# A change to a kernel

A Trainium2 kernel in Tile. Each change is traced through the code before it is run; then its result is given, and at the end why.

## The inputs

From the reference program:

~~~python
kernel_name = 'mk_gnn_resnorm_d1_gnn_r8_3df9fb'
_drawn_inputs = setup_inputs
def setup_inputs(seed: int=0):
    np.random.seed(seed)
    _w = jnp.asarray
    def _rec_inputs():
        import jax
        import jax.numpy as jnp
        _gk = jax.random.key(seed)
        x = -0.0006008 + 1.001 * jax.random.normal(jax.random.fold_in(_gk, 1), (6250, 128), jnp.float32)
        src = jax.random.randint(jax.random.fold_in(_gk, 2), (100000,), 0, 6250, jnp.int32)
        dst = jax.random.randint(jax.random.fold_in(_gk, 3), (100000,), 0, 6250, jnp.int32)
        _o = jnp.argsort(dst, stable=True)
        src = src[_o]
        dst = dst[_o]
        edge_attr_128 = 0.000167468 + 1.0002 * jax.random.normal(jax.random.fold_in(_gk, 11), (100000, 128), jnp.float32)
        return (x, src, dst, edge_attr_128)
    x, src, dst, edge_attr_128 = _rec_inputs()
    def _L0_gnn_setup():
        import jax, jax.numpy as jnp
        import numpy as np
        N_NODES = 2500
        N_EDGES = 40000
        D = 128
        LN_EPS = 1e-05
        key = jax.random.key(seed)
        k1, k2, k3, k4 = jax.random.split(key, 4)
        x = jax.random.normal(k1, (N_NODES, D), dtype=jnp.float32)
        edge_index = jax.random.randint(k2, (2, N_EDGES), 0, N_NODES, dtype=jnp.int64)
        edge_attr = jax.random.normal(k3, (N_EDGES, D), dtype=jnp.float32)
        W = jax.random.normal(k4, (3 * D, D), dtype=jnp.float32) / np.sqrt(3 * D)
        b = jnp.zeros((D,), dtype=jnp.float32)
        gamma = jnp.ones((D,), dtype=jnp.float32)
        beta = jnp.zeros((D,), dtype=jnp.float32)
        return {'x': x, 'edge_index': edge_index, 'edge_attr': edge_attr, 'W': W, 'b': b, 'gamma': gamma, 'beta': beta}
    _L0_gnn_all = _L0_gnn_setup()
    _L0_gnn_in = {k: v for k, v in _L0_gnn_all.items() if k in ('W', 'b', 'gamma', 'beta')}
    del _L0_gnn_all
    return {'x': x, 'src': src, 'dst': dst, 'edge_attr_128': edge_attr_128, 'L0_gnn_W': _L0_gnn_in['W'], 'L0_gnn_b': _L0_gnn_in['b'], 'L0_gnn_gamma': _L0_gnn_in['gamma'], 'L0_gnn_beta': _L0_gnn_in['beta']}
def setup_inputs(seed=0):
    import zlib
    import numpy as np
    out = dict(_drawn_inputs(seed))
    spreads = {'L0_gnn_b': (0.0, 0.1), 'L0_gnn_gamma': (1.0, 0.2), 'L0_gnn_beta': (0.0, 0.1)}
    factors = {}
    for name, (base, spread) in spreads.items():
        noise = np.random.default_rng([zlib.crc32(name.encode()), seed]).standard_normal(out[name].shape)
        drawn = base * np.exp(spread * noise) if base else spread * noise
        out[name] = jnp.asarray(drawn.astype(out[name].dtype))
    for name, factor in factors.items():
        out[name] = (out[name] * factor).astype(out[name].dtype)
    return out
~~~

## The kernel

This version passes the check below. Parts that the changes do not touch are left out, as marked.

~~~python
from contextlib import ExitStack
import concourse.bass as bass
import concourse.tile as tile
from concourse import mybir
from concourse._compat import with_exitstack
from concourse.masks import make_identity
F32 = mybir.dt.float32
BF16 = mybir.dt.bfloat16
F16 = mybir.dt.float16
I32 = mybir.dt.int32
AF = mybir.ActivationFunctionType
ALU = mybir.AluOpType
AX = mybir.AxisListType
P = 128
D = 128
LN_EPS = 1e-5
N = 6250
E = 100000
TILES = 782
LAST = E - (TILES - 1) * P
NB, BN = 50, 125
RUN = 8
NPAD = 6400
PT = 4
WN = 42
TABLES = [(0, 512), (0, 1536), (0, NPAD)]
PIECES = 196
TABLE_FROM = [0, 13, 45, PIECES]
# ... lines 29 to 40 stand in the diff
FN = 4
PG = 7
PG_AT = 192
XG = 4
ROW = 132
ACW = 130
MAGIC = 12582912.0
BIG = 1.0e4
TINY = 1.0e-12
def first_tiles():
    out = [0]
    for n, _, _, _ in SPLITS:
# ... lines 53 to 58 stand in the diff
    return t.unsqueeze(2).to_broadcast([t.shape[0], t.shape[1], n])
def row_bc(t, n):
    return t.unsqueeze(1).to_broadcast([t.shape[0], n, t.shape[1]])
def flat(t):
    return t.rearrange("p t d -> p (t d)")
def fast_path(ctx, tc, io, bad_d, found):
    nc = tc.nc
    first_tile = first_tiles()
    const = ctx.enter_context(tc.tile_pool(name="const", bufs=1))
    dram = ctx.enter_context(tc.tile_pool(name="dram", bufs=1, space=bass.MemoryType.DRAM))
    psum = ctx.enter_context(tc.tile_pool(name="psum", bufs=1, space=bass.MemoryType.PSUM))
    xb_d = [dram.tile([3, hi - lo, D], BF16, name=f"xb_d{k}") for k, (lo, hi) in enumerate(TABLES)]
    written = mybir.DependencyInfo(mybir.DependencyClass.Sync, mybir.DependencyReason.DATA)
    done = []
    def pe(i, cost=1):
# ... lines 74 to 81 stand in the diff
    early = ExitStack()
    setup = early.enter_context(tc.tile_pool(name="setup", bufs=1))
    proj_pool = early.enter_context(tc.tile_pool(name="proj", bufs=2))
    xT_of = {}
    def load_x(g, k):
        xT = proj_pool.tile([P, XG * P], F32, name="xT", bufs=3)
        n = min(XG * P, (NPAD, TABLES[1][1])[k] - g * XG * P)
        nc.sync.dma_start(xT[:, :n], io[("xT", "xN")[k]][:, g * XG * P:g * XG * P + n])
        xT_of[g, k] = xT
    n0 = SPLITS[0][3][0]
    b_bc = const.tile([P, D], F32, name="b_bc")
    gamma_bc = const.tile([P, D], F32, name="gamma_bc")
    beta_bc = const.tile([P, D], F32, name="beta_bc")
    w3 = const.tile([P, 3, D], F32, name="w3")
    w_in = io["W"].rearrange("(k p) d -> p k d", p=P)
    src_i = setup.tile([P, TILES], I32, name="src_i")
    dst_i = setup.tile([HALF, 2, PT * P], I32, name="dst_i")
    base_i = setup.tile([1, PIECES], I32, name="base_i")
    dst0_i = setup.tile([1, BY_PE, PT * P], I32, name="dst0_i")
    DG = 2
    held = {}
    def edge_feats(q):
        t0 = q * PT
        g = min(DG, PIECES - q)
        eT = edge.tile([P, DG * PT * P], F32, name="eT", bufs=3)
        for n in ([(0, g)] if q else [(i, 1) for i in range(g)]):
            c0, c1 = n[0] * PT * P, min((n[0] + n[1]) * PT * P, (TILES - t0) * P)
# ... lines 109 to 118 left out
    nc.scalar.dma_start(gamma_r, dram_ap(io["gamma"], 0, [[D, 1], [1, D]]))
    nc.sync.dma_start(src_i[:, :n0], io["srcT"][:, :n0])
    nc.scalar.dma_start(dst0_i, dram_ap(io["dstC"], 0, [[BY_PE * PT * P, 1], [PT * P, BY_PE],
# ... lines 122 to 133 left out
    def late_loads():
        nc.scalar.dma_start(w3[:, 0, :], w_in[:, 0, :])
        for t, v in ((b_bc, io["b"]), (beta_bc, io["beta"]), (gamma_bc, io["gamma"])):
            nc.scalar.dma_start(t, dram_ap(v, 0, [[0, P], [1, D]]))
# ... lines 138 to 148 left out
    beside_t = psum.tile([P, 512], F32, name="beside")
    beside, counts = beside_t[:, :PG_AT], beside_t[:, PG_AT:]
    iota_p, zero_p, at = beside[:, 0:P], beside[:, P:P + 1], beside[:, P + 8:P + 8 + NB]
    part = const.tile([P, 1], F32, name="part")
    before = const.tile([P, P], BF16, name="before")
# ... lines 154 to 157 left out
    minus_h = const.tile([P, P], BF16, name="minus_h")
    spare = const.tile([P, TMAX], F32, name="spare")
    part_w = const.tile([P, 1], F32, name="part_w")
    over_w = const.tile([P, 2], F32, name="over_w")
    def constants():
        nc.vector.tensor_copy(iota_p, iota_i)
        nc.vector.tensor_copy(iota_row, iota_i)
        nc.vector.tensor_copy(part, part_i)
        nc.vector.memset(zero_p, 0.0)
        nc.vector.tensor_scalar(over_w[:, 0:1], part, WN - 0.5, float(WN), op0=ALU.is_gt,
                                op1=ALU.mult)
        nc.vector.tensor_scalar(over_w[:, 1:2], part, 2 * WN - 0.5, float(WN), op0=ALU.is_gt,
                                op1=ALU.mult)
        nc.vector.tensor_scalar(before, iota_row, part, None, op0=ALU.is_gt)
        nc.vector.tensor_tensor(part_w, part, over_w[:, 0:1], op=ALU.subtract)
        nc.vector.tensor_tensor(part_w, part_w, over_w[:, 1:2], op=ALU.subtract)
        nc.vector.tensor_copy(ident_h, ident)
        nc.vector.tensor_scalar(minus_h, ident, -1.0, None, op0=ALU.mult)
    def more_constants():
        nc.vector.tensor_copy(ident_f16, ident)
        nc.vector.tensor_scalar(minus_f16, ident, -1.0, None, op0=ALU.mult)
        nc.vector.tensor_scalar(twice_f16, ident, 2.0, None, op0=ALU.mult)
    empty = const.tile([P, RUN, ROW], F32, name="empty")
    none = const.tile([P, 2], F32, name="none")
    nc.vector.memset(none[:, 0:1], 0.0)
    nc.vector.memset(none[:, 1:2], 200.0)
    def clean():
# ... lines 185 to 195 stand in the diff
    wmean = const.tile([P, 4], F32, name="wmean")
    w = const.tile([P, 3, D], F32, name="w")
    bias = const.tile([P, D], F32, name="bias")
    sgn_r = const.tile([1, D], BF16, name="sgn_r")
    def signs():
        nc.vector.tensor_scalar(gamma_r, gamma_r, 0.0, 2.0, op0=ALU.is_ge, op1=ALU.mult)
        nc.vector.tensor_scalar(sgn_r, gamma_r, -1.0, None, op0=ALU.add)
        spread = psum.tile([P, 512], F32, name="pa")[:, :D]
        nc.tensor.matmul(spread, ones_h[0:1, :], sgn_r, start=True, stop=True)
        nc.scalar.copy(sgn, spread)
    def weights(j0, j1):
        nc.vector.tensor_reduce(wsum[:, j0:j1], w3[:, j0:j1, :], axis=AX.X, op=ALU.add)
        nc.vector.tensor_scalar(wmean[:, j0:j1], wsum[:, j0:j1], 1.0 / D, None, op0=ALU.mult)
        for j in range(j0, j1):
            nc.vector.scalar_tensor_tensor(w[:, j, :], w3[:, j, :], wmean[:, j:j + 1], sgn,
                                           op0=ALU.subtract, op1=ALU.mult)
    def biases():
        nc.vector.tensor_reduce(wsum[:, 3:4], b_bc.unsqueeze(1), axis=AX.X, op=ALU.add)
        nc.vector.tensor_scalar(wmean[:, 3:4], wsum[:, 3:4], 1.0 / D, None, op0=ALU.mult)
        nc.vector.scalar_tensor_tensor(bias, b_bc, wmean[:, 3:4], sgn, op0=ALU.subtract,
                                       op1=ALU.mult)
    bkt = const.tile([P, TILES], F32, name="bkt")
    bkt_h = const.tile([P, TILES], BF16, name="bkt_h")
    sloc = const.tile([P, TILES], F32, name="sloc")
    src_f = setup.tile([P, TILES], F32, name="src_f")
    def source_blocks(t0, t1, part=None):
        c = slice(t0, t1)
# ... lines 223 to 234 left out
    def source_places(t0, t1, c):
# ... lines 236 to 238 left out
        for s, (_, k, _, _) in enumerate(SPLITS):
# ... lines 240 to 244 left out
        if t1 == TILES:
            for p0 in range(LAST, P, 32):
                nc.vector.memset(bkt_h[p0:p0 + 32, TILES - 1:TILES], 99.0)
# ... lines 248 to 262 left out
    def windows():
        nc.scalar.copy(flat(dst_f), flat(dst_i))
# ... lines 265 to 268 left out
        nc.gpsimd.dma_start(drel_d.rearrange("(p h) e -> p (h e)", h=2), flat(drel))
# ... lines 270 to 297 left out
    xa = tabs.tile([P, NB, 3 * D], BF16, name="xa")
    acc = tabs.tile([P, NB, ACW], F32, name="acc")
    n_proj = [-(-NB // XG), TABLES[1][1] // (XG * P)]
    n_banks = 0
    def store_part(xb_t, i):
        nc.sync.dma_start(dram_ap(xb_d[0], i * TABLES[0][1] * D, [[XG * D, P], [1, XG * D]]),
                          flat(xb_t[:, i]))
    def project(g, k):
# ... lines 306 to 309 left out
        name = ("sel", "sel", "tr", "sel")[n_banks % 4]
        n_banks += 1
        ps = psum.tile([P, XG, P], F32, name=name, bufs=BANKS[name])
        for j in range(m):
            nc.tensor.matmul(ps[:, j, :], xT[:, j * P:(j + 1) * P], w[:, min(k, 1), :],
                             start=j == 0, stop=j == m - 1, skip_group_check=True)
        yield
        full = ps[:, :m, :]
        if k == 0:
            o = [xa[:, t0:t0 + m, i * D:(i + 1) * D] for i in range(3)]
# ... lines 320 to 324 left out
        for i in range(2):
# ... lines 326 to 329 left out
            nc.tensor.matmul(full, minus_h, o[i], start=False, stop=True, skip_group_check=True)
            yield
        if g == 0 and k == 1:
# ... lines 333 to 335 left out
            nc.sync.dma_start(
                dram_ap(xb_d[1], 0, [[XG * D, P], [TABLES[1][1] * D, 3], [1, XG * D]]),
# ... lines 338 to 341 left out
        if k == 1:
            n0 = g * XG * P
            for (lo, hi), t in zip(TABLES[:2], xb_d):
                if lo <= n0 < hi:
                    nc.sync.dma_start(
                        dram_ap(t, (n0 - lo) * D, [[XG * D, P], [(hi - lo) * D, 3], [1, XG * D]]),
                        xb_t.rearrange("p i t d -> p i (t d)"))
        if k == 2:
            nc.sync.dma_start(
                dram_ap(xb_d[2], t0 * D, [[NB * D, P], [NPAD * D, 3], [1, m * D]]),
                xb_t[:, :, :m, :].rearrange("p i t d -> p i (t d)"))
        yield
    room = [const.tile([P, NB], F32, name=f"room{s}") for s in range(len(SPLITS))]
# ... lines 355 to 357 left out
    def places(s, t0, T):
        cap = SPLITS[s][1] * P
# ... lines 360 to 365 left out
        early = t0 < SPLITS[0][3][0] + SPLITS[0][3][1]
        parts = [(0, NB)] if early else [(0, NB // 2), (NB // 2, NB)]
        for b0, b1 in parts:
            nc.vector.tensor_tensor(oh_v[:, b0:b1, :], row_bc(bkt_h[:, t0:t0 + T], b1 - b0),
                                    col_bc(iota_p[:, b0:b1], T), op=ALU.is_equal)
            yield
        for b0, b1 in parts:
            nc.vector.tensor_tensor_scan(flat(sc_v[:, b0:b1, :]), flat(oh_v[:, b0:b1, :]),
                                         zero_p.to_broadcast([P, (b1 - b0) * T]),
                                         sc_v[:, b0 - 1, T - 1:T] if b0 else 0.0,
# ... lines 376 to 387 left out
        nc.vector.tensor_tensor(at, room[s], ps[:, 0:NB], op=ALU.add)
        nc.vector.tensor_tensor(room[s], room[s], ps[:, NB:2 * NB], op=ALU.add)
        nc.vector.tensor_tensor(at, at, end[:, :NB], op=ALU.subtract)
        for b0, b1 in parts:
            nc.vector.tensor_tensor(far_v[:, b0:b1, :], oh_v[:, b0:b1, :],
                                    col_bc(at[:, b0:b1], T), op=ALU.mult)
            if not early:
                nc.scalar.activation(flat(sc_v[:, b0:b1, :]), flat(sc_v[:, b0:b1, :]), AF.Square)
# ... lines 396 to 404 left out
        else:
# ... lines 406 to 411 left out
            for k, (wt, v, back) in enumerate(terms):
                for b in range(0, NB, PG):
# ... lines 414 to 417 left out
                    nc.tensor.matmul(sums[:, skip:c1 - c0], wt, row,
                                     start=(k == 0 and b == 0),
                                     stop=(k == len(terms) - 1 and b + PG >= NB),
                                     skip_group_check=True)
# ... lines 422 to 441 left out
    def check_early():
        n = place_pool.tile([P, NB], F32, name="n_edges")
        nc.vector.tensor_scalar(n, room[0], SPLITS[0][2] - 0.5, None, op0=ALU.is_gt)
        nc.vector.tensor_reduce(bad[:, 4:5], n.unsqueeze(1), axis=AX.X, op=ALU.max)
    def check_room(s):
        for s, r in [(s, room[s])]:
            _, k, f, _ = SPLITS[s]
# ... lines 449 to 465 left out
    HS, HG = 9, 3
    hs_of = [const.tile([P, HG * PT, ROW], F32, name=f"hs{i}") for i in range(HS // HG)]
    for h in hs_of:
        nc.gpsimd.memset(h[:, :, D:ROW], 0.0)
# ... lines 470 to 475 left out
    def edge_loads(q):
# ... lines 477 to 483 left out
        if q >= BY_PE:
            c1 = g * PT * P
            nc.sync.dma_start(
                db[:, :c1], dram_ap(drel_d, t0 * P, [[0, P], [1, c1]]))
# ... lines 488 to 499 left out
    def edge_hot(q):
# ... lines 501 to 505 left out
        if q < BY_PE:
            db = psum.tile([P, PT * P], F32, name="sel", bufs=BANKS["sel"])
# ... lines 508 to 511 left out
    def edges(s, q):
# ... lines 513 to 517 left out
        hp = psum.tile([P, PT, P], F32, name="hp", bufs=2)
        for j in range(m):
            at = slice(j * P, (j + 1) * P)
            pe(nc.tensor.matmul(hp[:, j, :], eT[:, at], w[:, 2, :], start=j == 0, stop=False,
                                skip_group_check=True), 4)
        for j in range(m):
            at = slice(j * P, (j + 1) * P)
            pe(nc.tensor.matmul(hp[:, j, :], oh[:3 * WN, at], win[:3 * WN, :],
                                start=False, stop=j == m - 1, skip_group_check=True))
        held["hp", q] = hp
    def evict(s, q):
        t0 = q * PT
        m = min(PT, TILES - t0)
        hs, hp = hs_all[q % HS], held.pop(("hp", q))
        if q % HG == 0:
            fill(q, HG)
        nc.scalar.copy(hs[:, :m, 0:D], hp[:, :m, :])
# ... lines 535 to 537 left out
    def scatters(n, tied):
        total, seen, at = sum(c for _, c in done), 0, []
        for i, c in done:
            seen += c
            while len(at) < n and seen * n >= (len(at) + 1) * total:
                at.append(i)
        done.clear()
        for k, (s, q, j) in enumerate(waiting[:n]):
            t = q * PT + j
            parts = P if t < TILES - 1 else LAST
            i = nc.gpsimd.indirect_dma_start(
                out=sorted_d[s][:, :],
                out_offset=bass.IndirectOffsetOnAxis(ap=place_i[:parts, t:t + 1], axis=0),
                in_=hs_all[q % HS][:parts, j, :], in_offset=None,
            )
            if tied:
                tc.add_manual_dep(i.ins, at[k].name, written, reason="rows behind products")
            tc.declare_no_dep(i.ins, group=f"scatter{s}", reason="rows of different edges")
            tc.add_to_no_dep_group(f"scatter{s}", i.ins)
            if q < EARLY:
                tc.declare_no_dep(i.ins, group="clear", reason="see check_early")
                tc.add_to_no_dep_group("early", i.ins)
        del waiting[:n]
    late = {}
    def open_late():
        early.close()
        late["blk"] = ctx.enter_context(tc.tile_pool(name="blk", bufs=2))
        late["fin"] = ctx.enter_context(tc.tile_pool(name="fin", bufs=2))
        late["turn"] = 0
        late["msg"] = [late["blk"].tile([P, KMAX, ACW], F32, name=f"msg{i}", bufs=1)
                       for i in range(MS)]
        for m in late["msg"]:
            nc.vector.memset(m[:, :, D:ACW], 1.0)
# ... lines 571 to 577 stand in the diff
    beta2 = const.tile([P, D], F32, name="beta2")
    rg = const.tile([P, D], F32, name="rg")
    def cuts():
        t = beta2
        nc.vector.tensor_tensor(g2, gamma_bc, sgn, op=ALU.mult)
        nc.vector.tensor_scalar(t, g2, 1.0e-30, None, op0=ALU.max)
        nc.vector.reciprocal(rg, t)
        nc.vector.tensor_tensor(t, rg, beta_bc, op=ALU.mult)
        nc.vector.tensor_scalar(t, t, -1.0, BIG, op0=ALU.mult, op1=ALU.min)
        nc.vector.tensor_scalar(cut, t, -BIG, None, op0=ALU.max)
        nc.vector.tensor_scalar(t, t, BIG, None, op0=ALU.is_ge)
        nc.vector.scalar_tensor_tensor(t, g2, TINY, t, op0=ALU.is_lt, op1=ALU.max)
        nc.vector.tensor_reduce(bad[:, 5:6], t.unsqueeze(1), axis=AX.X, op=ALU.max)
    AB = 4
    n_xs = -(-NB // AB)
    def acc_load(i):
        b0, m = i * AB, min(AB, NB - i * AB)
        nc.sync.dma_start(acc[:, b0:b0 + m, 0:D],
                          io["xblk"][:, b0 * D:(b0 + m) * D].rearrange("p (b d) -> p b d", d=D))
    def acc_scale(i0, i1):
        if i0 == 0:
            nc.vector.memset(acc[:, :, D:ACW], 0.0)
            late["rg"] = psum.tile([P, PT, P], F32, name="sel", bufs=BANKS["sel"])[:, 0, :]
            nc.vector.tensor_copy(late["rg"], rg)
        for i in range(i0, i1):
            b0, m = i * AB, min(AB, NB - i * AB)
# ... lines 604 to 627 stand in the diff
            self.ohe = blk.tile([P, KMAX, P], F32, name="ohe", bufs=4)
            nc.vector.tensor_tensor(self.ohe[:, :k, :],
                                    self.hl[:, :k, D:D + 1].to_broadcast([P, k, P]),
                                    row_bc(iota_p, k), op=ALU.is_equal)
        def turn(self):
            self.ohn = late["blk"].tile([P, KMAX, P], BF16, name="ohn", bufs=2)
            half = self.ohe.bitcast(BF16)
            for j0, m in [(0, self.k)]:
                tr = psum.tile([P, PT, P], F32, name="tr", bufs=BANKS["tr"]).bitcast(BF16)
                tr = tr.rearrange("p t (h d) -> p (t h) d", h=2)
                for j in range(m):
                    pe(nc.tensor.transpose(tr[:, j, :], half[:, j0 + j, 1::2], ident_h))
                self.tr = tr
        def turned(self):
            nc.scalar.copy(self.ohn[:, :self.k, :], self.tr[:, :self.k, :])
        def seed(self, g):
            j0, m = self.groups[g]
            self.sel[g] = psum.tile([P, PT, P], F32, name="sel", bufs=BANKS["sel"])
            nc.scalar.copy(self.sel[g][:, :m, :], self.hl[:, j0:j0 + m, 0:D])
        def pick(self, g):
            j0, m = self.groups[g]
            if g in self.sel:
                sel = self.sel[g]
            else:
                name = "hp" if (g + self.p * len(self.groups)) % 2 else "sel"
                sel = psum.tile([P, PT, P], F32, name=name, bufs=BANKS[name])
                nc.tensor.matmul(sel[:, :m, :], ident, self.hl[:, j0:j0 + m, 0:D], start=True,
# ... lines 655 to 665 stand in the diff
            sq = blk.tile([P, PT, P], F32, name="sq")
            for j in range(m):
                nc.scalar.activation(sq[:, j, :], self.sel[g][:, j, :], AF.Square,
                                     accum_out=ss[:, j:j + 1])
            std = blk.tile([P, PT], F32, name="std", bufs=4)
            nc.scalar.activation(std[:, :m], ss[:, :m], AF.Sqrt, bias=eps, scale=1.0 / D)
            self.std[g] = std
        def root(self, g):
            m = self.groups[g][1]
            self.rstd[g] = late["blk"].tile([P, PT], F32, name="rstd", bufs=4)
            nc.vector.reciprocal(self.rstd[g][:, :m], self.std[g][:, :m])
        def scale(self, g):
            j0, m = self.groups[g]
            rstd = self.rstd[g]
            for j in range(m):
                nc.vector.scalar_tensor_tensor(self.msg[:, j0 + j, 0:D], self.sel[g][:, j, :],
                                               rstd[:, j:j + 1], cut, op0=ALU.mult, op1=ALU.max)
        def sums(self, i=0):
            k = self.kp
# ... lines 685 to 694 stand in the diff
                                    op=ALU.add)
    beta_p = counts[:, 0:D]
    def beta_row():
        nc.vector.tensor_copy(beta_p, beta_bc)
# ... lines 699 to 714 stand in the diff
            nc.vector.tensor_tensor(self.ohe[:, :k, :],
                                    self.hl[:, :k, D:D + 1].to_broadcast([P, k, P]),
                                    row_bc(iota_p, k), op=ALU.is_equal)
        def turn(self):
            self.ohn = late["blk"].tile([P, KMAX, P], BF16, name="ohn", bufs=2)
            half = self.ohe.bitcast(BF16)
            tr = psum.tile([P, PT, P], F32, name="tr", bufs=BANKS["tr"]).bitcast(BF16)
            self.tr = tr.rearrange("p t (h d) -> p (t h) d", h=2)
            for j in range(self.k):
                nc.tensor.transpose(self.tr[:, j, :], half[:, j, 1::2], ident_h)
        def turned(self):
            nc.scalar.copy(self.ohn[:, :self.k, :], self.tr[:, :self.k, :])
        def seed(self, g, engine):
            j0, m = g * self.kp, self.kp
            name = "hp" if (self.p0 + g) % 4 == 3 else "sel"
            sel = psum.tile([P, PT, P], F32, name=name, bufs=BANKS[name])
            if engine is nc.scalar:
                nc.scalar.copy(sel[:, :m, :], self.hl[:, j0:j0 + m, 0:D])
            else:
                nc.tensor.matmul(sel[:, :m, :], ident, self.hl[:, j0:j0 + m, 0:D], start=True,
                                 stop=False, skip_group_check=True)
            self.sel[g] = sel
        def pick(self, g, engine=None):
            j0, m = g * self.kp, self.kp
# ... lines 739 to 749 stand in the diff
            for g in range(self.n):
                sq = blk.tile([P, PT, P], F32, name="sq")
                for j in range(self.kp):
                    jj = g * self.kp + j
                    nc.scalar.activation(sq[:, j, :], self.sel[g][:, j, :], AF.Square,
                                         accum_out=ss[:, jj:jj + 1])
            self.std = blk.tile([P, KMAX], F32, name="std8", bufs=3)
            nc.scalar.activation(self.std[:, :self.k], ss[:, :self.k], AF.Sqrt, bias=eps,
                                 scale=1.0 / D)
        def root(self):
            self.rstd = late["blk"].tile([P, KMAX], F32, name="rstd8", bufs=3)
            nc.vector.reciprocal(self.rstd[:, :self.k], self.std[:, :self.k])
            self.msg = late["msg"][late["turn"] % MS]
            late["turn"] += 1
        def scale(self, g):
            for j in range(self.kp):
                jj = g * self.kp + j
                nc.vector.scalar_tensor_tensor(self.msg[:, jj, 0:D], self.sel[g][:, j, :],
                                               self.rstd[:, jj:jj + 1], cut, op0=ALU.mult,
                                               op1=ALU.max)
        def sums(self, g):
            if (self.p0 + g) % 2:
                pa_t = psum.tile([P, PT, P], F32, name="hp", bufs=BANKS["hp"])
                pa = flat(pa_t)
            else:
# ... lines 775 to 784 stand in the diff
            nc.vector.tensor_tensor(acc[:, b:b + 2, :], acc[:, b:b + 2, :], self.pa[g],
                                    op=ALU.add)
        def begin(self, engine):
            b0, m = self.b0, self.m
            y = late["fin"].tile([P, FN, D], F32, name="y", bufs=4)
            self.y = y[:, :m, :]
            engine.tensor_tensor(self.y, acc[:, b0:b0 + m, 0:D], row_bc(g2, m), op=ALU.mult)
        def stats(self):
            self.total = late["fin"].tile([P, FN], F32, name="total", bufs=4)
            for j in range(self.m):
                nc.vector.scalar_tensor_tensor(self.y[:, j, :], beta_p,
                                               acc[:, self.b0 + j, D:D + 1], self.y[:, j, :],
                                               op0=ALU.mult, op1=ALU.add,
                                               accum_out=self.total[:, j:j + 1])
        def var(self):
            fin = late["fin"]
            fsq = late["blk"].tile([P, PT, P], F32, name="sq")
            var = fin.tile([P, FN], F32, name="var", bufs=2)
            for j in range(self.m):
                nc.scalar.activation(fsq[:, j, :], self.y[:, j, :], AF.Square, scale=-float(D),
                                     bias=self.total[:, j:j + 1], accum_out=var[:, j:j + 1])
            self.fstd = fin.tile([P, FN], F32, name="fstd", bufs=3)
            nc.scalar.activation(self.fstd[:, :self.m], var[:, :self.m], AF.Sqrt, bias=eps,
                                 scale=1.0 / D ** 3)
        def norm(self):
            fin, m = late["fin"], self.m
            self.frstd = fin.tile([P, FN], F32, name="frstd", bufs=3)
            nc.vector.reciprocal(self.frstd[:, :m], self.fstd[:, :m])
            self.shift = fin.tile([P, FN], F32, name="shift", bufs=3)
            nc.vector.scalar_tensor_tensor(self.shift[:, :m], self.total[:, :m], -1.0 / D,
                                           self.frstd[:, :m], op0=ALU.mult, op1=ALU.mult)
        def end(self, last=None):
# ... lines 817 to 829 left out
            nc.sync.dma_start(io["out"][:, self.b0 * D:(self.b0 + m) * D], flat(y))
    n_split = len(SPLITS)
    def run(g, n=1):
        for _ in range(n):
# ... lines 834 to 836 left out
    for s in range(n_split):
        t = first_tile[s]
        for T in SPLITS[s][3]:
# ... lines 840 to 846 left out
    def warm_up(n):
        for _ in range(n):
            ps = psum.tile([P, PT, P], F32, name="hp", bufs=2)
            nc.tensor.matmul(flat(ps), ones_h, row_bc(ones_h, PT), start=True, stop=True)
# ... lines 851 to 899 left out
    for n, (want, g, T, s) in enumerate(pieces):
# ... lines 901 to 919 left out
    for s in range(n_split - 1):
        n = 0 if SPLITS[s][1] > 2 else TWINS if s == n_split - 2 else NB // 4
# ... lines 922 to 949 left out
    def work(n):
        nonlocal n_steps
        for _ in range(n):
# ... lines 953 to 975 left out
    def clear_pairs(s, n):
        for p0 in range(cleared[s], min(cleared[s] + n, NB // 2)):
            i = clear(s, p0, 1, nc.sync)
# ... lines 979 to 981 left out
            cleared[s] = p0 + 1
    ahead = 3
    for s, (n_tiles, _, _, _) in enumerate(SPLITS):
        p0, p1 = first_tile[s] // PT, -(-first_tile[s + 1] // PT)
        slots = p1 - p0
        for i in range(slots):
            q = p0 + i
# ... lines 989 to 1028 left out
    units = [Unit(sum(sizes[:i]), n) for i, n in enumerate(sizes)]
    n = len(units)
    late["turn"] = len(pairs)
    def at(i):
        return 0 <= i < n
    def tail(i):
        u = lambda j: units[i + j]
        if at(i - 1):
            u(-1).root()
            u(-1).scale(0)
        if at(i):
            u(0).pick(0)
        if at(i - 1) and u(-1).n > 1:
            u(-1).scale(1)
        if at(i):
            if u(0).n > 1:
                u(0).pick(1, nc.scalar if i <= 3 else None)
        if at(i + 2):
            u(2).ones()
            if at(i + 4):
                u(4).load()
        if at(i - 3):
            u(-3).var()
        if at(i + 1):
            u(1).turn()
        if at(i):
            u(0).square()
        if at(i + 1):
            u(1).turned()
        if at(i - 1):
            for g in range(u(-1).n):
                u(-1).sums(g)
                u(-1).add(g)
            u(-1).begin(nc.gpsimd)
        if at(i - 2):
            u(-2).stats()
        if at(i - 3):
            u(-3).norm()
            u(-3).end()
    n_tail = 4 * (len(pairs) - 1) + LEAD + 4
    work(n_tail - n_steps)
    for i in range(3):
        units[i].load()
    work(3)
    units[0].ones()
    units[3].load()
    work(1)
    units[0].turn()
    work(1)
    units[0].turned()
    work(1)
    units[0].pick(0, nc.scalar)
    units[1].ones()
    work(2)
    units[1].turn()
    units[0].square()
    work(n_tail + 11 - n_steps)
    assert not steps_at and not others and all(cleared[s] == NB // 2 for s in cleared)
    units[2].ones()
    units[4].load()
    units[1].turned()
    for i in range(1, n - 1):
        tail(i)
    tc.no_sync_barrier()
    tc.mark_branch_hint_location("general", "LikelyTaken", engines=(
        mybir.EngineType.PE, mybir.EngineType.DVE, mybir.EngineType.Activation,
        mybir.EngineType.Pool, mybir.EngineType.SP))
    a, b, c, d = units[-4:]
    assert c.n == d.n == 1
    c.root()
    c.scale(0)
    d.pick(0)
    d.square()
    a.var()
    c.sums(0)
    d.root()
    d.scale(0)
    d.sums(0)
    c.add(0)
    c.begin(nc.gpsimd)
    a.norm()
    a.end()
    b.stats()
    b.var()
    d.add(0)
    d.begin(nc.vector)
    d.stats()
    d.var()
    c.stats()
    c.var()
    for u in (b, d, c):
        u.norm()
        u.end(nc.scalar if u is d else nc.vector)
    order.close()
@with_exitstack
def gnn_resnorm_kernel(ctx, tc, io):
    nc = tc.nc
    keep = ctx.enter_context(tc.tile_pool(name="keep", bufs=1))
    bad_t = keep.tile([1, 1], I32, name="bad_t")
    with ExitStack() as inner:
        found = []
        fast_path(inner, tc, io, bad_t, found)
    with tc.If(found[0] > 0, preferred_fallthrough_block=True, label="general"):
        with ExitStack() as inner:
            general_path(inner, tc, io)
G_CHUNK = 16
G_GROUP = 4
G_NODES = 8
def general_path(ctx, tc, io):
    nc = tc.nc
    src, dst, ea = io["src"], io["dst"], io["ea"]
    n_rows = -(-(N + P) // P) * P
    zrows = n_rows // P
    const = ctx.enter_context(tc.tile_pool(name="g_const", bufs=1))
    dram = ctx.enter_context(tc.tile_pool(name="g_dram", bufs=1, space=bass.MemoryType.DRAM))
    psum = ctx.enter_context(tc.tile_pool(name="g_psum", bufs=2, space=bass.MemoryType.PSUM))
    xa_d = dram.tile([N, D], F32, name="g_xa_d")
    xb_d = dram.tile([N, D], F32, name="g_xb_d")
    tables = [dram.tile([n_rows, D], F32, name=f"g_acc{k}") for k in range(G_GROUP)]
    groups = [(b0, min(G_NODES, NB - b0)) for b0 in range(0, NB, G_NODES)]
    def by_block(t, b0, n):
        return dram_ap(t, b0 * D, [[NB * D, BN], [D, n], [1, D]])
    x_sb = const.tile([P, NB, D], F32, name="g_x_sb")
    nc.sync.dma_start(flat(x_sb), io["xblk"])
# ... lines 1153 to 1161 left out
    for t, v in ((b_bc, io["b"]), (gamma_bc, io["gamma"]), (beta_bc, io["beta"])):
        nc.scalar.dma_start(t, dram_ap(v, 0, [[0, P], [1, D]]))
# ... lines 1164 to 1167 left out
    before = const.tile([P, P], F32, name="g_before")
    nc.vector.tensor_scalar(before, kmm, 0.0, None, op0=ALU.is_ge)
# ... lines 1170 to 1173 left out
    with tc.tile_pool(name="g_node", bufs=2) as node:
# ... lines 1175 to 1178 left out
        for b0, n in groups:
            xa = node.tile([P, G_NODES, D], F32, name="g_xa")
            xb = node.tile([P, G_NODES, D], F32, name="g_xb")
            for j in range(n):
                pt = psum.tile([P, G_GROUP, D], F32, name="g_pt")
                nc.tensor.transpose(pt[:, 0, :BN], x_sb[:BN, b0 + j, :], ident[:BN, :BN])
                xT = node.tile([P, D], F32, name="g_xT")
                nc.scalar.copy(xT[:, :BN], pt[:, 0, :BN])
                ph = psum.tile([P, G_GROUP, D], F32, name="g_ph")
                nc.tensor.matmul(ph[:BN, 0:2, :], xT[:, :BN], wn, start=True, stop=True)
                nc.vector.tensor_tensor(xa[:BN, j, :], ph[:BN, 0, :], b_bc[:BN], op=ALU.add)
                nc.scalar.copy(xb[:BN, j, :], ph[:BN, 1, :])
            for t, o in ((xa, xa_d), (xb, xb_d)):
                nc.sync.dma_start(by_block(o, b0, n), t[:BN, :n, :])
# ... lines 1193 to 1196 left out
        parts = P if n else E - e0
        chunks.append((e0, parts, max(n, 1)))
        e0 += parts * max(n, 1)
    def rows_ap(t, row0, parts, per_part, row):
        return dram_ap(t, row0 * row, [[per_part * row, parts], [1, per_part * row]])
    with tc.tile_pool(name="g_load", bufs=2) as load, tc.tile_pool(name="g_work", bufs=2) as work:
        for e0, parts, n in chunks:
            et = load.tile([P, G_CHUNK, D], F32, name="g_et")
            nc.sync.dma_start(flat(et[:parts, :n, :]), rows_ap(ea, e0, parts, n, D))
# ... lines 1206 to 1210 left out
            nc.sync.dma_start(srow[:parts, :parts * n],
                              dram_ap(src, e0, [[0, parts], [1, parts * n]]))
# ... lines 1213 to 1218 left out
            for j0 in range(0, n, G_GROUP):
                m = min(G_GROUP, n - j0)
                ga = work.tile([P, G_GROUP, D], F32, name="g_ga")
                gb = work.tile([P, G_GROUP, D], F32, name="g_gb")
                for t, tab, ix in ((ga, xa_d, si), (gb, xb_d, di)):
                    for j in range(m):
                        nc.gpsimd.indirect_dma_start(
                            out=t[:parts, j, :], out_offset=None, in_=tab[:, :],
                            in_offset=bass.IndirectOffsetOnAxis(
                                ap=ix[:parts, j0 + j:j0 + j + 1], axis=0),
# ... lines 1229 to 1231 left out
                for j in range(m):
                    nc.vector.scalar_tensor_tensor(
                        same[:parts, j, :parts], srow_t[:, j0 + j, :],
                        sf[:parts, j0 + j:j0 + j + 1], before[:parts, :parts],
# ... lines 1236 to 1238 left out
                nc.vector.scalar_tensor_tensor(
                    first[:parts, :m], count[:parts, :m], 1.5, soff[:parts, j0:j0 + m],
# ... lines 1241 to 1245 left out
                pt = psum.tile([P, G_GROUP, D], F32, name="g_pt")
                for j in range(m):
                    nc.tensor.transpose(pt[:, j, :parts], et[:parts, j0 + j, :],
# ... lines 1249 to 1251 left out
                ph = psum.tile([P, G_GROUP, D], F32, name="g_ph")
# ... lines 1253 to 1278 left out
                msg = work.tile([P, G_GROUP, D], F32, name="g_msg")
                nc.scalar.activation(msg[:parts, :m, :], z[:parts, :m, :], AF.Relu)
                pm = psum.tile([P, G_GROUP, D], F32, name="g_pm")
                for j in range(m):
                    nc.tensor.matmul(pm[:parts, j, :], same[:parts, j, :parts], msg[:parts, j, :],
# ... lines 1284 to 1292 left out
    with tc.tile_pool(name="g_fin", bufs=2) as fin:
        for b0, n in groups:
            accs = []
            for k, t in enumerate(tables):
                a = fin.tile([P, G_NODES, D], F32, name=f"g_a{k}")
                (nc.sync, nc.scalar)[k % 2].dma_start(a[:BN, :n, :], by_block(t, b0, n))
                accs.append(a[:BN, :n, :])
            a0 = accs[0]
            for a in accs[1:] + [x_sb[:BN, b0:b0 + n, :]]:
# ... lines 1302 to 1315 left out
            nc.sync.dma_start(io["out"][:BN, b0 * D:(b0 + n) * D], flat(y[:BN, :n, :]))
# ... lines 1317 to 1350 left out
~~~

## The check

Each version is built for the chip and then run in the instruction-level simulator with its race detector on. The run must end, and the outputs must be finite and agree with the reference within bounds. A version can fail by a data race, a semaphore race, a deadlock, NaN or inf, wrong values, a read of memory that it has not written, or a refusal by the build. The simulator fills memory that was never written with NaN and refuses most reads of bytes that still belong to an earlier tile. Tile gives a tile its slot at its first write; tiles of one tag take their slots in the order in which the code first writes them, while other ready work may be reordered; a deadlock over slots is found when the kernel is built.

## Change 1, to the kernel above

~~~diff
--- before.py
+++ after.py
@@ -29,12 +29,12 @@
 HALF = PIECES // 2
 BANKS = {"hp": 2, "sel": 3, "tr": 1}
 SPLITS = [(168, 4, 320, [12, 24, 44, 44, 44]),
-          (124, 3, 192, [42, 42, 40]),
+          (172, 4, 320, [43, 43, 43, 43]),
           (124, 3, 192, [42, 42, 40]),
           (124, 3, 192, [42, 42, 40]),
           (80, 2, 128, [40, 40]),
-          (80, 2, 128, [40, 40]),
-          (82, 2, 128, [42, 40])]
+          (56, 1.5, 96, [28, 28]),
+          (58, 1.5, 96, [30, 28])]
 EARLY = 19
 TMAX = 44
 BY_PE = 4
@@ -53,6 +53,12 @@
         out.append(out[-1] + n)
     assert out[-1] == TILES
     return out
+def pair_rows(s):
+    return int(2 * SPLITS[s][1]) * P
+def shares(kp, j):
+    if j % 2 == 0 and j == kp - 1:
+        return [(h, slice(h * P // 2, (h + 1) * P // 2)) for h in range(2)]
+    return [(j % 2, slice(0, P))]
 def dram_ap(t, offset, ap):
     return bass.AP(tensor=t.tensor, offset=t.offset + offset, ap=ap)
 def col_bc(t, n):
@@ -74,8 +80,8 @@
         done.append((i.ins, cost))
         return i
     drel_d = dram.tile([PIECES, PT * P], BF16, name="drel_d")
-    sorted_d = [dram.tile([NB * k * P + n * P, ROW], F32, name=f"sorted{s}")
-                for s, (n, k, _, _) in enumerate(SPLITS)]
+    sorted_d = [dram.tile([NB // 2 * pair_rows(s) + n * P, ROW], F32, name=f"sorted{s}")
+                for s, (n, _, _, _) in enumerate(SPLITS)]
     tabs = ctx.enter_context(tc.tile_pool(name="tabs", bufs=1))
     place_pool = ctx.enter_context(tc.tile_pool(name="place", bufs=1))
     edge = ctx.enter_context(tc.tile_pool(name="edge", bufs=2))
@@ -185,11 +191,11 @@
         nc.scalar.copy(flat(empty), none[:, 0:1].to_broadcast([P, RUN * ROW]))
         nc.scalar.copy(empty[:, :, D], none[:, 1:2].to_broadcast([P, RUN]))
     def clear(s, p0, n, queue):
-        _, k, f, _ = SPLITS[s]
-        parts = 2 * (k * P - f) // RUN
+        f, rows = SPLITS[s][2], pair_rows(s)
+        parts = (rows - 2 * f) // RUN
         return queue.dma_start(
-            dram_ap(sorted_d[s], 2 * (p0 * k * P + f) * ROW,
-                    [[RUN * ROW, parts], [2 * k * P * ROW, n], [1, RUN * ROW]]),
+            dram_ap(sorted_d[s], (p0 * rows + 2 * f) * ROW,
+                    [[RUN * ROW, parts], [rows * ROW, n], [1, RUN * ROW]]),
             row_bc(flat(empty[:parts, :, :]), n))
     sgn = const.tile([P, D], F32, name="sgn")
     wsum = const.tile([P, 4], F32, name="wsum")
@@ -571,7 +577,7 @@
         for _ in range(BANKS["sel"]):
             sel = psum.tile([P, PT, P], F32, name="sel", bufs=BANKS["sel"])
             nc.tensor.matmul(flat(sel), ones_h, row_bc(ones_h, PT), start=True, stop=True)
-    KMAX = 2 * max(k for _, k, _, _ in SPLITS)
+    KMAX = int(2 * max(k for _, k, _, _ in SPLITS))
     MS = 2
     cut = const.tile([P, D], F32, name="cut")
     g2 = const.tile([P, D], F32, name="g2")
@@ -604,24 +610,30 @@
             nc.vector.tensor_tensor(acc[:, b0:b0 + m, 0:D], acc[:, b0:b0 + m, 0:D],
                                     row_bc(late["rg"], m), op=ALU.mult)
     loaded = {}
+    def load_rows(s, p, rows):
+        k, at = pair_rows(s) // P, p * pair_rows(s) * ROW
+        m = k // 2 * 2
+        nc.sync.dma_start(flat(rows[:, :m, :]),
+                          dram_ap(sorted_d[s], at, [[m * ROW, P], [1, m * ROW]]))
+        if m < k:
+            for h, c in shares(k, m):
+                nc.sync.dma_start(rows[c, m, :],
+                                  dram_ap(sorted_d[s], at + (m * P + h) * ROW,
+                                          [[2 * ROW, P // 2], [1, ROW]]))
     def load_pairs(s, p, n):
-        k = 2 * SPLITS[s][1]
+        k = pair_rows(s) // P
         rows = late["blk"].tile([P, KMAX, ROW], F32, name="hl", bufs=4)
         for i in range(n):
-            nc.sync.dma_start(flat(rows[:, i * k:(i + 1) * k, :]),
-                              dram_ap(sorted_d[s], (p + i) * k * P * ROW,
-                                      [[k * ROW, P], [1, k * ROW]]))
+            load_rows(s, p + i, rows[:, i * k:(i + 1) * k, :])
         loaded[s, p] = rows
     class Pairs:
         def __init__(self, turn, s, p, n):
-            self.s, self.p, self.n, self.kp = s, p, n, 2 * SPLITS[s][1]
+            self.s, self.p, self.n, self.kp = s, p, n, pair_rows(s) // P
             self.k = n * self.kp
             self.msg = late["msg"][turn % MS]
             m = -(-self.k // -(-self.k // PT))
             self.groups = [(j0, min(m, self.k - j0)) for j0 in range(0, self.k, m)]
             self.sel, self.std, self.rstd = {}, {}, {}
-        def block(self, j):
-            return 2 * (self.p + j // self.kp) + j % 2
         def ones(self):
             blk, k = late["blk"], self.k
             self.hl = loaded.pop((self.s, self.p))
@@ -655,11 +667,12 @@
                                  stop=False, skip_group_check=True)
                 self.sel[g] = sel
             for j in range(m):
-                b = self.block(j0 + j)
-                for i in range(3):
-                    pe(nc.tensor.matmul(sel[:, j, :], self.ohn[:, j0 + j, :],
-                                        xa[:, b, i * D:(i + 1) * D], start=False,
-                                        stop=j == m - 1 and i == 2, skip_group_check=True))
+                p, jj = self.p + (j0 + j) // self.kp, (j0 + j) % self.kp
+                for h, c in shares(self.kp, jj):
+                    for i in range(3):
+                        pe(nc.tensor.matmul(sel[c, j, :], self.ohn[:, j0 + j, c],
+                                            xa[:, 2 * p + h, i * D:(i + 1) * D], start=False,
+                                            stop=j == m - 1 and i == 2, skip_group_check=True))
         def square(self, g):
             blk, m = late["blk"], self.groups[g][1]
             ss = blk.tile([P, PT], F32, name="ss", bufs=4)
@@ -685,10 +698,11 @@
             pa_t = psum.tile([P, 512], F32, name="pa")
             self.pa = pa_t[:, :2 * ACW].rearrange("p (h d) -> p h d", h=2)
             for h in range(2):
-                for j in range(h, k, 2):
-                    pe(nc.tensor.matmul(self.pa[:, h, :], self.ohe[:, i * k + j, :],
-                                        self.msg[:, i * k + j, :],
-                                        start=(j == h), stop=(j == k - 2 + h)), 4)
+                parts = [(j, c) for j in range(k) for g, c in shares(k, j) if g == h]
+                for j, c in parts:
+                    pe(nc.tensor.matmul(self.pa[:, h, :], self.ohe[c, i * k + j, :],
+                                        self.msg[c, i * k + j, :],
+                                        start=(j == h), stop=(j == parts[-1][0])), 4)
         def add(self, i=0):
             b = 2 * (self.p + i)
             nc.vector.tensor_tensor(acc[:, b:b + 2, :], acc[:, b:b + 2, :], self.pa,
@@ -699,16 +713,14 @@
     class Unit:
         def __init__(self, p0, n):
             self.p0, self.n, self.s = p0, n, len(SPLITS) - 1
-            self.kp = 2 * SPLITS[self.s][1]
+            self.kp = pair_rows(self.s) // P
             self.k, self.b0, self.m = n * self.kp, 2 * p0, 2 * n
             self.sel = {}
         def load(self):
             self.hl = late["blk"].tile([P, KMAX, ROW], F32, name="hl", bufs=4)
             for i in range(self.n):
                 j0 = i * self.kp
-                nc.sync.dma_start(flat(self.hl[:, j0:j0 + self.kp, :]),
-                                  dram_ap(sorted_d[self.s], (self.p0 + i) * self.kp * P * ROW,
-                                          [[self.kp * ROW, P], [1, self.kp * ROW]]))
+                load_rows(self.s, self.p0 + i, self.hl[:, j0:j0 + self.kp, :])
         def ones(self):
             k = self.k
             self.ohe = late["blk"].tile([P, KMAX, P], F32, name="ohe", bufs=4)
@@ -739,11 +751,12 @@
             self.seed(g, engine)
             sel = self.sel[g]
             for j in range(m):
-                b = 2 * (self.p0 + g) + j % 2
-                for i in range(3):
-                    nc.tensor.matmul(sel[:, j, :], self.ohn[:, j0 + j, :],
-                                     xa[:, b, i * D:(i + 1) * D], start=False,
-                                     stop=j == m - 1 and i == 2, skip_group_check=True)
+                for h, c in shares(m, j):
+                    for i in range(3):
+                        nc.tensor.matmul(sel[c, j, :], self.ohn[:, j0 + j, c],
+                                         xa[:, 2 * (self.p0 + g) + h, i * D:(i + 1) * D],
+                                         start=False, stop=j == m - 1 and i == 2,
+                                         skip_group_check=True)
         def square(self):
             blk = late["blk"]
             ss = blk.tile([P, KMAX], F32, name="ss8", bufs=3)
@@ -775,10 +788,11 @@
                 pa = psum.tile([P, 512], F32, name="pa")
             pa = pa[:, :2 * ACW].rearrange("p (h d) -> p h d", h=2)
             for h in range(2):
-                for j in range(h, self.kp, 2):
+                parts = [(j, c) for j in range(self.kp) for i, c in shares(self.kp, j) if i == h]
+                for j, c in parts:
                     jj = g * self.kp + j
-                    nc.tensor.matmul(pa[:, h, :], self.ohe[:, jj, :], self.msg[:, jj, :],
-                                     start=(j == h), stop=(j == self.kp - 2 + h))
+                    nc.tensor.matmul(pa[:, h, :], self.ohe[c, jj, :], self.msg[c, jj, :],
+                                     start=(j == h), stop=(j == parts[-1][0]))
             self.pa = {**getattr(self, "pa", {}), g: pa}
         def add(self, g):
             b = self.b0 + 2 * g
~~~

### Trace

1. The hunks, in order.
- `SPLITS`: split 1 becomes `(172, 4, 320, ...)`; splits 5 and 6 become 56 and 58 tiles with k = 1.5, f = 96.
- `pair_rows(s)` and `shares(kp, j)` are new helpers.
- `sorted_d` is sized from `pair_rows`.
- `clear`: partition count and DRAM offsets come from `pair_rows`.
- `KMAX` is wrapped in `int`.
- `load_rows` is new: one DMA for the even tiles, two half-partition DMAs for an odd last tile of tag `hl`; `block` is removed.
- `Pairs.pick`: matmuls into `sel[c, j, :]` (tags `sel`, `hp`).
- `Pairs.sums`: matmuls with `ohe[c, ...]` and `msg[c, ...]` into tag `pa`.
- `Unit.kp`, `Unit.load`, `Unit.pick`, `Unit.sums`: the same edits (tags `sel`, `hp`, `pa`).

2. Tile counts. 168 + 172 + 124 + 124 + 80 + 56 + 58 = 782 = `TILES`, so the assert holds. Inner lists: 4 × 43 = 172, 28 + 28 = 56, 30 + 28 = 58, none above `TMAX` = 44. First tiles are 0, 168, 340, 464, 588, 668, 724, each a multiple of `PT` = 4. `KMAX` = int(2 × 4) = 8, unchanged.

3. Sizes for k = 1.5. `pair_rows` = 3 × 128 = 384, so `kp` = 3. `sorted_d[6]` has 25 × 384 + 58 × 128 = 17024 rows. For integer k the size equals the old `NB * k * P + n * P`. `cap = SPLITS[s][1] * P` becomes the float 192.0; its uses and those of k in `check_room` are left out.

4. `clear`. For k = 1.5: parts = (384 − 192) // 8 = 24, offset row p0 × 384 + 192, 24 × 8 = 192 rows, ending exactly at the pair's end. For k = 4: (1024 − 640) // 8 = 48, equal to the old 2 × 192 // 8. Rows 0 to 191 of a k = 1.5 pair must come from scatters, which needs 96 edges per block. Mean fill in split 5 is 56 × 128 / 50 = 143, spread about 12, so 96 is four spreads below and 192 four above. Split 6 has 57 × 128 + 32 = 7328 edges, mean 147. Split 1 has mean 440 between 320 and 512, 3.4 spreads under the cap. Should a bound break, `tc.If(found[0] > 0)` runs `general_path`.

5. `load_rows` with k = 3, m = 2. The first DMA gives partition p rows 2p and 2p + 1 of the pair, rows 0 to 255. `shares(3, 2)` returns `(0, 0:64)` and `(1, 64:128)`. Half h reads rows 256 + h + 2i for i = 0 to 63, the last being row 382 or 383, inside the 384. Partitions 0–63 of tile 2 take even rows, 64–127 odd rows. The old `block(j)` used `j % 2` with an even row count per partition, so row parity is the block; the new split keeps that. All 128 partitions of tiles 0 to 2 are written before `ones` reads `hl[:, :k, D:D + 1]`. Last pair, p = 24: the final row is 24 × 384 + 383 = 9599, below 9600. For even k, `m < k` is false and the DMA equals the old one.

6. Room in `KMAX`. Two pairs give k = 6 ≤ 8 tiles; `tr` viewed as bf16 holds 8 tiles of 128. `Pairs.groups` with k = 6: m = ceil(6 / 2) = 3, groups (0, 3) and (3, 3); with k = 3 one group (0, 3). `Unit.seed` uses m = 3 ≤ `PT`. Some of the lines that choose n per split are left out.

7. `pick`. For jj = 0 and 1 the matmul is the old one with block 2p + jj. For jj = 2, `ohn[:, j, c]` is 128 partitions by 64 columns, and the output `sel[c, j, :]` starts at partition 0 or 64. Both contract over all 128 partitions, so these are column tiles, not row tiles. The Trainium skill, "PSUM — Partial Sum Buffer", states that different column tiles may use one bank at once on disjoint partitions. All have `start=False`, so no bit is cleared. The seeding matmul with `start=True` writes `sel[:, :m, :]` on all four quadrants and sets the bits of the three tiles' columns, so the halves add. A ScalarE seed in `Unit.seed` needs bits left set on columns 0 to 383; every earlier printed full-width matmul on those tags covers at least these columns, and the half outputs together cover all quadrants. The values of `pick` follow.

8. `sums` with k = 3, run by hand. h = 0: parts = (0, 0:128), (2, 0:64). h = 1: parts = (1, 0:128), (2, 64:128). The issue order on TensorE is:
- M1: j = 0, 128 rows, into `pa[:, 0, :]`, start.
- M2: j = 2, rows 0–63, into `pa[:, 0, :]`, stop.
- M3: j = 1, 128 rows, into `pa[:, 1, :]`, start.
- M4: j = 2, rows 64–127, into `pa[:, 1, :]`, stop.
M3's start clears the bank's bits after group 0 has issued its last matmul; the data stay. `lhsT` and `rhs` both start at partition 64 in M4, a legal row position. The flags and the sums are right.

9. Do these writes come from different row tiles into one bank? `pa` is `[P, 512]` fp32, 2048 bytes per partition, one bank; both halves occupy columns 0 to 259 of it, on all 128 partitions. M2 sits at row tile 0 of a 64-row tiling, M4 at row tile 64. The same skill page states that different row tiles must not access one bank at the same time, that software has to synchronise them, and that such writes raise the collision error. The Trainium skill, "TensorE: Matmul & The Clock Gate", states that matmuls on distinct row groups run concurrently, starting and ending in program order; order of ends does not exclude overlap. Tile gives two TensorE instructions that write one tile queue order only and adds no semaphore between them. Only M3, using all rows, stands between M2 and M4. The skill does not say that one intervening full-row matmul drains M2's writes before M4's begin, and no line of `sums` places a wait there. `pe(...)` only records the instruction. Before the change every matmul of `sums` used 128 rows, so the pairing is new. It arises in `Pairs.sums` for split 5 and in every `Unit.sums`, also on tag `hp`.

10. Remaining places. `square` and `scale` read full 128-partition `sel` tiles, written per step 7, and `add` reads `pa`, written per step 8. No SBUF or PSUM tile grows. `SPLITS[s][1] > 2` still evaluates for 1.5. No wait is removed with `block`.

11. Weighing. Counts, addresses, flags and values close on printed lines. The float `cap` cannot be followed. What stays open is step 9: two writes from row tiles 0 and 64 into the one `pa` bank with no semaphore between them, present in the instruction stream on every schedule. The doubt is whether M3 counts as ordering them. The forecast is a PSUM bank conflict reported as a data race, first at `sums` in split 5, unless M3 separates the pair, in which case the version passes.

Verdict before the run: it fails with a data race (chance of passing: 42 in 100).

### Result

The version failed with a data race.

~~~text
PsumBankConflict: PSUM bank conflict (core 0): PE WRITE(pa_16700) and the earlier PE WRITE(pa_16700) both use PSUM bank 3, partitions 0-31, and nothing orders them: the earlier instruction is PE instruction #10907 and engine PE is only synchronized with PE instructions through #10845. PSUM collision: two Tensor Engine matmuls from different row tiles (stationary operands at SBUF partitions 0 and 64, tiling mode 64x128) write the same PSUM bank quadrant (partitions 0-127 and 0-127) without ordering. The PE array runs different row tiles of one tiling mode concurrently; on trn2 this is NRT error 1004 (PSUM_COLLISION) at 4 or more fp32 columns per matmul and silently wrong sums at 1-2 columns.
Prior Instruction I-16702 :  PE Matmult out=[dt.float32@pa_16700_set:[[512, 128], [1, 130]]] in=[dt.float32@msg1_2550_set+260:[[1040, 64], [1, 130]], dt.float32@ohe_16413_set+256:[[1024, 64], [1, 128]]] start_tensor_calc=False stop_tensor_calc=True tile_size=(64, 128) tile_position=(0, 0) 
Current Instruction I-16704 :  PE Matmult out=[dt.float32@pa_16700_set+130:[[512, 128], [1, 130]]] in=[dt.float32@msg1_2550_set+66820:[[1040, 64], [1, 130]], dt.float32@ohe_16413_set+65792:[[1024, 64], [1, 128]]] start_tensor_calc=False stop_tensor_calc=True tile_size=(64, 128) tile_position=(64, 0)  update:S[PE_49]+=4
~~~

## Why change 1 failed

Another version passed the same check. Against the failing version:

~~~diff
--- before.py
+++ after.py
@@ -29,11 +29,12 @@
 HALF = PIECES // 2
 BANKS = {"hp": 2, "sel": 3, "tr": 1}
 SPLITS = [(168, 4, 320, [12, 24, 44, 44, 44]),
-          (172, 4, 320, [43, 43, 43, 43]),
           (124, 3, 192, [42, 42, 40]),
           (124, 3, 192, [42, 42, 40]),
           (80, 2, 128, [40, 40]),
-          (56, 1.5, 96, [28, 28]),
+          (80, 2, 128, [40, 40]),
+          (80, 2, 128, [40, 40]),
+          (68, 2, 128, [34, 34]),
           (58, 1.5, 96, [30, 28])]
 EARLY = 19
 TMAX = 44
@@ -781,23 +782,20 @@
                                                self.rstd[:, jj:jj + 1], cut, op0=ALU.mult,
                                                op1=ALU.max)
         def sums(self, g):
-            if (self.p0 + g) % 2:
-                pa_t = psum.tile([P, PT, P], F32, name="hp", bufs=BANKS["hp"])
-                pa = flat(pa_t)
-            else:
-                pa = psum.tile([P, 512], F32, name="pa")
-            pa = pa[:, :2 * ACW].rearrange("p (h d) -> p h d", h=2)
+            if g == 0:
+                one = psum.tile([P, 512], F32, name="pa")
+                two = flat(psum.tile([P, PT, P], F32, name="hp", bufs=BANKS["hp"]))
+                self.pa = [t[:, :self.n * ACW].rearrange("p (g d) -> p g d", g=self.n)
+                           for t in (one, two)]
             for h in range(2):
                 parts = [(j, c) for j in range(self.kp) for i, c in shares(self.kp, j) if i == h]
                 for j, c in parts:
                     jj = g * self.kp + j
-                    nc.tensor.matmul(pa[:, h, :], self.ohe[c, jj, :], self.msg[c, jj, :],
+                    nc.tensor.matmul(self.pa[h][:, g, :], self.ohe[c, jj, :], self.msg[c, jj, :],
                                      start=(j == h), stop=(j == parts[-1][0]))
-            self.pa = {**getattr(self, "pa", {}), g: pa}
-        def add(self, g):
-            b = self.b0 + 2 * g
-            nc.vector.tensor_tensor(acc[:, b:b + 2, :], acc[:, b:b + 2, :], self.pa[g],
-                                    op=ALU.add)
+        def add(self, h):
+            b = acc[:, self.b0 + h:self.b0 + self.m:2, :]
+            nc.vector.tensor_tensor(b, b, self.pa[h], op=ALU.add)
         def begin(self, engine):
             b0, m = self.b0, self.m
             y = late["fin"].tile([P, FN, D], F32, name="y", bufs=4)
@@ -1072,7 +1070,8 @@
         if at(i - 1):
             for g in range(u(-1).n):
                 u(-1).sums(g)
-                u(-1).add(g)
+            for h in range(2):
+                u(-1).add(h)
             u(-1).begin(nc.gpsimd)
         if at(i - 2):
             u(-2).stats()
@@ -1119,12 +1118,14 @@
     d.scale(0)
     d.sums(0)
     c.add(0)
+    c.add(1)
     c.begin(nc.gpsimd)
     a.norm()
     a.end()
     b.stats()
     b.var()
     d.add(0)
+    d.add(1)
     d.begin(nc.vector)
     d.stats()
     d.var()
~~~

With `kp` = 3, `shares(3, 2)` splits tile 2 into partitions 0–63 and 64–127. `sums` then contracts `ohe[c, ...]` against `msg[c, ...]` over 64 rows: h = 0 at row tile 0, h = 1 at row tile 64. Both write one `[P, 512]` fp32 tile `pa`, a single bank, on all 128 partitions.

The offsets match: I-16702 reads `msg1` at 260 = 2 × 130; I-16704 at 66820 = 64 × 1040 + 260, writing column 130. The caller is likely `Pairs.sums` in the 56-tile split. The original `sums` always used 128 rows, so no such pair existed.

The rule comes from the Trainium skill, "PSUM — Partial Sum Buffer", and the message agrees: different row tiles of one tiling mode must not write the same PSUM bank quadrant unsynchronised. The message does not count the full-row matmul between them as ordering.

The repair gives `Unit.sums` two tiles, `one` and `two`, indexed `self.pa[h]`, so each bank sees one 64-row position; that is a cure. `SPLITS` keeps 1.5 only in the last split, so `Pairs.sums` likely never meets an odd `kp`; its fault stays latent.

On a chip such overlap gives error 1004. Whether the intervening matmul prevents the overlap was not run.

The trace in hindsight. Step 9 decided it, on the issue order of step 8: M2 and M4 are the reported pair, at tile positions (0, 0) and (64, 0), output columns 0 and 130 of `pa`. The result settles the doubt of step 11: the checker does not accept M3 as ordering them.

"First at `sums` in split 5" is likely; the message names `pa` and tile 2, not the class. The second site, `Unit.sums`, is rewritten in the passing version.

Steps 3, 4 and 6 rested on left-out lines (`cap`, the bound checks, part of the choice of n per split). The ScalarE-seed claim of step 7 is too wide as worded: the printed `Unit.sums` matmuls on tag `hp` cover only columns 0 to 259, and their `start` clears that bank's bits. Whether one of them comes before a ScalarE seed on `hp` depends on the unprinted `sizes`, and this result does not settle it.

To carry over. When a change slices the contraction partitions of a matmul's operands, list each resulting matmul's row tile and PSUM bank.
